# A change to a kernel

A Trainium2 kernel in raw Bass. Each change is traced through the code before it is run; then its result is given, and at the end why.

## The inputs

From the reference program:

~~~python
kernel_name = 'mk_flamingo_gated_d1_seqx_r4_ee61b5'
~~~

The reference program's inputs, by name, type and shape:

~~~text
x: float32 [4, 512, 256]
ctx_1024: float32 [4, 512, 256]
g_xattn: float32 [1]
g_ffn: float32 [1]
L0_xattn_W_proj: float32 [256, 256]
L0_xattn_b_proj: float32 [256]
L0_ffn_Wg: float32 [8, 256]
L0_ffn_W1: float32 [8, 512, 256]
L0_ffn_W2: float32 [8, 512, 256]
L0_ffn_W3: float32 [8, 256, 512]
~~~

## The kernel

This version passes the check below. Parts that the changes do not touch are left out, as marked.

~~~python
from contextlib import ExitStack
import numpy as np
import concourse.bass as bass
from concourse import mybir
F32 = mybir.dt.float32
BF16 = mybir.dt.bfloat16
F16 = mybir.dt.float16
U32 = mybir.dt.uint32
I32 = mybir.dt.int32
ALU = mybir.AluOpType
ACT = mybir.ActivationFunctionType
AX = mybir.AxisListType
P = 128
B, T, D = 4, 512, 256
H, HD, WINDOW = 16, 16, 64
E, FI, TOPK = 8, 512, 2
NTOK = B * T
TPB = T // P
NT = NTOK // P
DB, FB = D // P, FI // P
# ... lines 21 to 24 left out
PARTS = 6 * HD
ROWS = PARTS + 3
GROUP = 4
NG = H // GROUP
SLOTS_OF = (((0, 1, 2), (3, 5), (4,)), ((2, 3, 4), (1, 5), (0,)))
NEG = -1e30
REGION = NTOK + P
NTILES = NTOK * TOPK // P + E - 1
# ... lines 33 to 37 left out
STAGES = (0, 1, 2, 0, 1, 2, 0, 1, 3, 4, 5, 6, 2, 0, 1, 3)
def stage_of(i):
    n = i - E
    before = [m for m in range(n) if STAGES[m] == STAGES[n]]
# ... lines 42 to 56 left out
SHEADS = [(0, 3), (3, 3), (6, 2)]
NS = DB * len(SHEADS)
def max_unit(i):
    half, i = divmod(i, NS * TPB // 2)
# ... lines 61 to 63 left out
def constants():
# ... lines 65 to 67 left out
    for kind in range(3):
# ... lines 69 to 92 left out
    c[:, C_P] = p
    pad = np.zeros((E + SPARE, P, ROW), np.float32)
# ... lines 95 to 116 stand in the diff
            if b + 1 < B and first <= v:
                due = min(NS * TPB, -(-NS * TPB * (v + 1 - first) // (last - first)))
            banks = [("smax", b + 1, u) for u in range(taken, due)]
            taken = due
# ... lines 121 to 133 left out
            elif b > 0:
                steps.append(("pv", b - 1, 4 * NG - 1))
                steps.append(("yout", b - 1, NG - 1))
            steps += banks[2:]
# ... lines 138 to 147 stand in the diff
                    if SCANS[i] == (b, v):
                        steps.append(("wscan", i))
# ... lines 150 to 153 left out
            else:
                steps += {0: [("wturn",)], 1: [("wcast",)]}.get(v, [])
                if 2 <= v < 4 * NG - 1:
# ... lines 157 to 163 stand in the diff
    steps.append(("yout", B - 1, NG - 1))
    b = B - 1
    highs, lows = iter(range(splits, NCHUNKS)), iter(range(splits, NCHUNKS))
    last = ["high", ("yturn", b, NG - 1), "high", ("ynorm", b, NG - 1), ("pturn", b, 0), ("pturn", b, 1), "high", "low", "low",
            ("proj", b, 0), "high", "low", ("proj", b, 1), ("ln2", b), "high", "low", ("xn2", b), "high", "low", ("gturn", b, 0),
            ("gturn", b, 1), "high", ("gate", b, 0), ("gate", b, 1), ("top2", b, 0), ("gates", b, 0), ("rank", b, 0),
            "high", "low", ("scores2", b), ("top2", b, 1), ("gates", b, 1), ("rank", b, 1), ("send", b, 0),
            ("send", b, 1), ("table",)]
    for step in last:
# ... lines 173 to 175 left out
def routed(b, part):
    if b == B - 1:
# ... lines 178 to 193 stand in the diff
        def bank(name, n=1):
            return stack.enter_context(nc.psum_tensor(name, [P, 512 * n], F32))
        def sem(name):
            return stack.enter_context(nc.semaphore(name))
        CF, CB = sb("CF", [P, NCF]), sb("CB", [P, NCB], BF16)
        X = sb("X", [P, NT, D])
        C = sb("C", [P, 2, TPB, D])
        VA = sb("VA", [P, 2, TPB, H, 2 * HD])
        XN = sb("XN", [P, TPB, DB, HD, H // DB])
        PART = sb("PART", [P, 2, 3, DB, T], BF16)
        RES = sb("RES", [P, DB, T])
        QS = sb("QS", [P, 2, H, T], BF16)
        KS = sb("KS", [P, 2, H, T], BF16)
# ... lines 207 to 209 left out
        WRAW = W1S[:, 1:1 + E, :]
        WP, WG, BT = sb("WP", [P, DB, D]), sb("WG", [P, DB, E]), sb("BT", [P, D])
        YS = sb("YS", [P, T])
        YN = sb("YN", [P, TPB, D])
        YR = sb("YR", [P, TPB, GROUP])
# ... lines 215 to 221 stand in the diff
        VE2, RS2 = sb("VE2", [P, TPB]), sb("RS2", [P, TPB])
        GT = sb("GT", [P, 2])
# ... lines 224 to 242 left out
        UP = sb("UP", [P, 3], I32)
        DOWN = sb("DOWN", [P, 3])
# ... lines 245 to 251 stand in the diff
        WF = [W1S[:, :, :].rearrange("p e i -> p (e i)").bitcast(F16),
              KS[:, :, :, :].rearrange("p a h t -> p (a h t)").bitcast(F16),
# ... lines 254 to 268 left out
        PT = [bank("PT0"), bank("PT1")]
        PS = [bank("PS0"), bank("PS1")]
        PK = [bank("PK0"), bank("PK1")]
        PY = bank("PY")
        PM = bank("PM")
        tail = {("pturn", B - 1, 0): PT[0], ("pturn", B - 1, 1): PT[1], ("proj", B - 1, 0): PS[0],
# ... lines 275 to 277 left out
        for half in range(2):
            tail["pturn", B - 2, half] = tail["gturn", B - 2, half] = PT[half]
# ... lines 280 to 289 stand in the diff
        x_in = [sem(f"x_in{b}") for b in range(B)]
        ctx_in_ready = [sem(f"ctx_in{b}") for b in range(B)]
        small_in, pad_in, spare_out = (sem(n) for n in (
            "small_in", "pad_in", "spare_out"))
        ones_in, w_in, cb_in = sem("ones_in"), sem("w_in"), sem("cb_in")
        setup_done, tanh_done, bias_done = sem("setup_done"), sem("tanh_done"), sem("bias_done")
        pool_step, dve_step, act_step = sem("pool_step"), sem("dve_step"), sem("act_step")
        var_ready, rstd_ready, var2_ready, rstd2_ready = (sem(n) for n in (
            "var_ready", "rstd_ready", "var2_ready", "rstd2_ready"))
        ct_in = [sem(f"ct_in{b}") for b in range(B)]
# ... lines 300 to 306 stand in the diff
        k_ready, exp_ready, pv_done = sem("k_ready"), sem("exp_ready"), sem("pv_done")
        y_out = sem("y_out")
        pm_full, pm_free = sem("pm_full"), sem("pm_free")
        xn2_ready, sel_ready, pos_ready, sent = sem("xn2_ready"), sem("sel_ready"), sem("pos_ready"), sem("sent")
        rows_copied = sem("rows_copied")
        diff_ready, ediff_ready = sem("diff_ready"), sem("ediff_ready")
        ends_ready = sem("ends_ready")
        w_raw_in = [sem(f"w_raw_in{e}") for e in range(E)]
        stage_in = [sem(f"stage_in{i}") for i in range(max(STAGES) + 1)]
        w_scanned, w_power, em_ready, scales_ready, w_high, w_low = (sem(n) for n in (
            "w_scanned", "w_power", "em_ready", "scales_ready", "w_high", "w_low"))
        gates_ready = sem("gates_ready")
        xhigh_ready, xlow_ready = sem("xhigh_ready"), sem("xlow_ready")
        table_ready, tile_admitted = sem("table_ready"), sem("tile_admitted")
        xt_in = [sem(f"xt_in{i}") for i in range(4)]
        xg_in = [sem(f"xg_in{i}") for i in range(8)]
        ht_in = [sem(f"ht_in{i}") for i in range(4)]
        f_h1, f_sil, f_h2, f_hs, f_high, f_low, f_y, f_yo = (sem(n) for n in (
            "f_h1", "f_sil", "f_h2", "f_hs", "f_high", "f_low", "f_y", "f_yo"))
        f_gate, f_cross = sem("f_gate"), sem("f_cross")
        x_out, silu_loaded = sem("x_out"), sem("silu_loaded")
        f_added = [sem("f_added0"), sem("f_added1")]
# ... lines 329 to 331 left out
        def raw(i):
            w, e = SPLIT_ORDER[i]
            return WRAW[:, e, :] if w == 0 else STAGE[stage_of(i)[0]]
        def keys_of(t, j):
# ... lines 336 to 358 stand in the diff
            for e in experts:
                row = queue.value_load(PPOS[0:1, e:e + 1], min_val=e * REGION, max_val=e * REGION + NTOK)
                queue.dma_start(xs[bass.ds(row, P), :], PAD[:, e, :]).then_inc(spare_out, 16)
        @block.sync
        def _(sp):
            def load_x(b):
                sp.dma_start(X[:, b * TPB:(b + 1) * TPB, :], x[b * T:(b + 1) * T, :].rearrange(
                    "(t p) d -> p t d", p=P)).then_inc(x_in[b], 16)
            def load_ctx(b):
                sp.dma_start(C[:, b % 2, :, :], ctx_in[b * T:(b + 1) * T, :].rearrange(
                    "(t p) d -> p t d", p=P)).then_inc(ctx_in_ready[b], 16)
            def load_turned(b):
                sp.dma_start(CT[:, :, :], ctx_t[:, :, b * T:(b + 1) * T]).then_inc(ct_in[b], 16)
            load_x(0)
            sp.dma_start(CF[:, :], cst[:, :]).then_inc(const_in, 16)
            load_turned(0)
            sp.dma_start(CB[:, :].bitcast(I32), cstb[:, :]).then_inc(cb_in, 16)
            for step in steps:
                if step[0] == "wload":
                    i = step[1]
                    sp.wait_ge(w_scanned, i - E + 1)
                    sp.dma_start(WRAW[:, i % E], (w2, w3, w1)[i // E][:, i % E].rearrange(
# ... lines 381 to 387 stand in the diff
                    w, e = SPLIT_ORDER[i]
                    if w == 0:
# ... lines 390 to 395 stand in the diff
                    elif stage >= 3:
                        sp.wait_ge(pv_done, 16 * B)
                    sp.dma_start(STAGE[stage], (w1, w2, w3)[w][:, e].rearrange(
# ... lines 399 to 442 stand in the diff
            sp.wait_ge(table_ready, 1)
            sp.wait_ge(sent, 16 * NT * TOPK)
            sp.wait_ge(spare_out, 16 * (1 + E))
            def row_of(j):
                return sp.value_load(TX[0:1, 0, j:j + 1], min_val=0, max_val=(E * REGION + (SPARE - 1) * P))
            def load(j, row):
                sp.dma_start_transpose(XT[:, j % 4, :, :, :].rearrange("p s b t -> p (s b) t"),
                                       xs[bass.ds(row, P), 0:D].bitcast(F16)).then_inc(xt_in[j % 4], 16)
            def turn_h(j):
                if j >= 4:
                    sp.wait_ge(f_y, j - 3)
                sp.wait_ge(f_low, j + 1)
# ... lines 455 to 467 left out
        def _(pool):
            done = [0]
            def chain(ins):
                done[0] += 1
                ins.then_inc(pool_step, 1)
                pool.wait_ge(pool_step, done[0])
# ... lines 474 to 477 left out
            for step in steps:
                kind = step[0]
                if kind == "ln1":
                    b = step[1]
                    pool.wait_ge(var_ready, b + 1)
# ... lines 483 to 502 stand in the diff
                    pool.wait_ge(xn_ready, 4 * (b + 1))
                    pool.wait_ge(bias_done, 1)
# ... lines 505 to 513 left out
                elif kind == "gturn" and step[2] == 1:
                    b = step[1]
                    pool.wait_ge(xlow_ready, b + 1)
                    pool.tensor_copy(XRH[1][:, :, D:2 * D], XRH[0][:, :, D:2 * D]).then_inc(rows_copied, 1)
# ... lines 518 to 528 left out
            def scatter(j):
                before = pool.value_load(TX[0:1, 2, j:j + 1], min_val=16, max_val=16 * NTILES) if j else None
# ... lines 531 to 533 left out
                if j:
                    pool.wait_ge(f_added[(j + 1) % 2], before)
# ... lines 536 to 543 left out
        def _(act):
            for step in steps:
# ... lines 546 to 559 stand in the diff
                    else:
                        act.wait_ge(q_turned, 4 * (b + 1))
# ... lines 562 to 568 stand in the diff
                    act.wait_ge(small_in, 16 * 3)
# ... lines 570 to 576 stand in the diff
                elif kind == "score":
                    b, v, pair = step[1:]
                    kt, n = v % 4, 16 * b + v
# ... lines 580 to 583 left out
                    act.wait_ge(k_ready, 2 * n + pair + 1)
# ... lines 585 to 588 left out
                elif kind == "yout":
                    b, g = step[1:]
# ... lines 591 to 597 stand in the diff
                    act.wait_ge(xn2_ready, 4 * (b + 1))
                    nc.scalar.activation(XRH[k][:, :, 0:D], XN2, ACT.Copy, scale=X_SCALE).then_inc(xhigh_ready, 1)
                elif kind == "whigh":
# ... lines 601 to 604 left out
                    if i == E:
                        act.wait_ge(k_ready, 32 * (B - 1))
                    if i == 2 * E:
                        act.wait_ge(k_ready, 32 * B)
# ... lines 609 to 657 left out
        def _(dve):
            done = [0]
            use = [0]
# ... lines 661 to 690 left out
            for step in steps:
# ... lines 692 to 702 left out
                elif kind == "xn":
# ... lines 704 to 706 left out
                    if b:
                        dve.wait_ge(q_turned, 4 * b)
                    for t in range(TPB):
                        nc.vector.tensor_scalar(
                            XN[:, t, :, :, :], X[:, 4 * b + t, :].rearrange("p (h b c) -> p b c h", b=DB, h=H // DB),
                            MV[:, b, t, 0:1], RS[:, b, t:t + 1], ALU.subtract, ALU.mult).then_inc(xn_ready, 1)
# ... lines 713 to 719 stand in the diff
                        dve.wait_ge(parts_ready[1 - side], 2 * b + 2 * side)
                    one, two, three = (PART[:, side, part, :, :] for part in range(3))
# ... lines 722 to 727 left out
                    nc.vector.tensor_copy(two, RES[:, :, :]).then_inc(parts_ready[side], 1)
                    dve.wait_ge(parts_ready[side], 2 * b + 1)
                    nc.vector.tensor_tensor(three, RES[:, :, :], two, ALU.subtract).then_inc(parts_ready[side], 1)
# ... lines 731 to 749 left out
                elif kind == "mturn":
# ... lines 751 to 754 left out
                    nc.vector.tensor_copy(MT[:, b % 2, :], PM[0:3 * H, 0:T // 2].bitcast(BF16)
                                          ).then_inc(pm_free, 1)
                elif kind == "ynorm":
# ... lines 758 to 771 stand in the diff
                elif kind == "proj":
                    b, half = step[1:]
# ... lines 774 to 776 left out
                    nc.vector.scalar_tensor_tensor(
                        out=X[:, i:i + 2, :], in0=bank_of(step)[:, :].rearrange("p (t d) -> p t d", t=2), scalar=TG[:, 0:1],
                        in1=X[:, i:i + 2, :], op0=ALU.mult, op1=ALU.add).then_inc(pm_free, 1)
                    dve.wait_ge(pm_free, use[0])
# ... lines 781 to 787 left out
                    chain(last)
                    nc.vector.tensor_scalar(VE2[:, :], MV2[:, :, 1], EPS, None, ALU.add).then_inc(var2_ready, 1)
# ... lines 790 to 796 stand in the diff
                        nc.vector.tensor_scalar(XN2[:, t, :], X[:, 4 * b + t, :], MV2[:, t, 0:1],
                                                RS2[:, t:t + 1], ALU.subtract, ALU.mult).then_inc(xn2_ready, 1)
                elif kind == "wscan":
                    i = step[1]
                    dve.wait_ge(w_raw_in[i % E], 16 * (i // E + 1))
# ... lines 802 to 840 left out
                elif kind in ("gate", "scores2"):
                    if kind == "scores2":
                        step = ("gate", B - 1, 1)
                    b, half = step[1:]
# ... lines 845 to 923 left out
            def gate(j):
# ... lines 925 to 933 left out
            for j in range(NTILES + 3):
                if j < NTILES:
                    product(j)
                    gate(j)
                if j >= 3:
# ... lines 939 to 950 stand in the diff
            idle = {("pv", B - 1, 4 * NG - 1): (3, PK[0]), ("yturn", B - 1, NG - 1): (3, PK[0]),
                    ("pturn", B - 1, 1): (3, PK[0]), ("proj", B - 1, 1): (26, PK[0]), ("gturn", B - 1, 1): (3, PS[0])}
            pe.wait_ge(const_in, 16)
            for before, step in zip([None] + steps, steps + [None]):
# ... lines 955 to 958 left out
                kind = step[0]
                if kind == "qturn":
# ... lines 961 to 968 stand in the diff
                            last = nc.tensor.transpose(PT[blk][:, t * P:(t + 1) * P],
                                                       XN[:, t, blk, :, :].rearrange("p c h -> p (c h)"), ident)
                        last.then_inc(q_turned, 1)
                elif kind == "smax":
                    b, (t, heads) = step[1], max_unit(step[2])
                    if step == ("smax", 0, 0):
                        pe.wait_ge(cb_in, 16)
# ... lines 976 to 986 stand in the diff
                    i = NS * TPB * b + step[2]
                    nh = len(heads)
                    bank_, taken = max_bank(i)
                    if taken > 0:
                        pe.wait_ge(max_taken, taken)
# ... lines 992 to 1003 left out
                                                    start=False, stop=True, skip_group_check=True)
                    last.then_inc(s_ready, 1)
# ... lines 1006 to 1023 stand in the diff
                    b, v, pair = step[1:]
                    g, kt, n = v // 4, v % 4, 16 * b + v
# ... lines 1026 to 1031 left out
                    if n >= 1:
                        pe.wait_ge(exp_ready, 2 * n + pair - 1)
                    bank_ = PK[pair][:, 0:2 * w].rearrange("p (h q) -> p h q", h=2)
                    nc.tensor.matmul(bank_, ident_b,
# ... lines 1036 to 1042 stand in the diff
                    last.then_inc(k_ready, 1)
                elif kind == "pv":
                    b, v = step[1:]
                    g, kt, n = v // 4, v % 4, 16 * b + v
                    lo, hi, _ = queries_of(kt)
                    pe.wait_ge(exp_ready, 2 * n + 2)
                    if v == 0:
                        pe.wait_ge(v_ready, b + 1)
                        if b == 0:
                            pe.wait_ge(setup_done, 4)
                    if kt == 0 and n > 0:
# ... lines 1054 to 1082 stand in the diff
                            c = (t * DB + blk) * P
                            last = nc.tensor.transpose(bank_of(step)[:, c:c + P], src[:, blk * P:(blk + 1) * P], ident)
                    last.then_inc(pm_full, 1)
# ... lines 1086 to 1097 stand in the diff
                            last = nc.tensor.matmul(bank_of(step)[:, t * n:(t + 1) * n], ts_of(step)[:, t, blk, :], w[:, blk, :],
                                                    start=(blk == 0), stop=(blk == DB - 1))
                    last.then_inc(pm_full, 1)
                elif kind == "rank":
# ... lines 1102 to 1111 stand in the diff
                    nc.tensor.matmul(bank_[:, 0:n], CB[:, C_ONE:C_ONE + P],
                                     AC[:, t0:t1, :].rearrange("p t e -> p (t e)"),
# ... lines 1114 to 1118 left out
            def products(bank_, turned, blocks, w, e, n, done):
# ... lines 1120 to 1124 left out
                last.then_inc(done, 1)
# ... lines 1126 to 1134 left out
            def hidden(j, r, e):
                pe.wait_ge(xt_in[r % 4], 4 * (j - r % 4) + 16)
                products(P1[r % 2], XT[:, r % 4], DB, 0, e, FI, f_h1)
                products(P2[r % 2], XT[:, r % 4], DB, 1, e, FI, f_h2)
# ... lines 1139 to 1145 stand in the diff
            pe.wait_ge(w_low, NCHUNKS)
            first = [expert(j) for j in range(3)]
# ... lines 1148 to 1206 left out
~~~

## The check

Each version is built for the chip and then run in the instruction-level simulator with its race detector on. The run must end, and the outputs must be finite and agree with the reference within bounds. A version can fail by a data race, a semaphore race, a deadlock, NaN or inf, wrong values, a read of memory that it has not written, or a refusal by the build. The simulator fills memory that was never written with NaN and refuses most reads of bytes that still belong to an earlier tile. The race detector takes semaphore waits and drains, with what follows from them, as order. Queue order serves between TensorE's matmuls and transposes, except in the row-tile case below; on another engine it does not order a compute instruction's write after an earlier compute instruction's read, whatever the distance. It also counts as data races, when nothing orders them, two engines on one PSUM bank and 32-partition quadrant, reads included; two matmuls from different row tiles of one tiling mode into one bank and quadrant; and two Pool instructions in which different Q7 cores both read or both write the same 16 partitions, the cores being counted from each operand's start partition. A wait on an engine's compute instruction covers its earlier compute instructions. Most reads of SBUF or PSUM bytes last written under another tensor's name are refused, padding included.

## Change 1, to the kernel above

~~~diff
--- before.py
+++ after.py
@@ -95,22 +95,28 @@
     spare = np.maximum(np.arange(E + SPARE) - E + 1, 0)
     pad[:, :, D] = (NTOK + spare[:, None] * P + p[None, :]).astype(np.int32).view(np.float32)
     return c, np.ascontiguousarray(cb), pad
-SCAN_UNIT = ((10, 11, 12, 13, 14, 15), (0, 0, 1, 1, 2, 2, 3, 3, 4), (0, 0, 1, 1, 2, 2, 3, 3, 4))
+SCAN_UNIT = ((8, 9, 10, 11, 12, 13, 14, 15), (2, 6, 11, 12, 13, 14, 14, 15), (2, 4, 6, 7, 9, 10, 12, 13))
 SCANS = [(b, v) for b, units in enumerate(SCAN_UNIT) for v in units]
-PREPARE = {2: ["ln1"], 12: ["xn"], 13: ["kpart1", "qturn", "xbias"], 14: ["ksplit", "qpart1"], 15: ["qsplit"]}
+PREPARE = ({7: ["kpart1", "ln1"], 8: ["ksplit", "xn"], 9: ["qturn", "xbias"], 10: ["qpart1"], 11: ["qsplit"], 12: ["even"]},
+           {4: ["kpart1", "ln1"], 5: ["ksplit", "xn"], 8: ["qturn"], 9: ["qpart1"], 10: ["qsplit"], 11: ["even"],
+            12: ["xbias"]})
+def heads_of(g):
+    first = DB * GROUP * (g % 2) + g // 2
+    return range(first, first + DB * GROUP - 1, DB)
 def prepare(b, names):
-    made = {"kpart1": ("part1", b, 0), "ksplit": ("split", b, 0), "qpart1": ("part1", b, 1), "qsplit": ("split", b, 1)}
+    made = {"even": ("stack", b, 0), "kpart1": ("part1", b, 0), "ksplit": ("split", b, 0), "qpart1": ("part1", b, 1), "qsplit": ("split", b, 1)}
     return [made.get(name, (name, b)) for name in names]
 def schedule():
-    steps = [("ln1", 0), ("xn", 0), ("qturn", 0), ("part1", 0, 0), ("split", 0, 0), ("stack", 0, 0), ("part1", 0, 1),
-             ("split", 0, 1), ("stack", 0, 1), ("vcopy", 0), ("part1", 1, 0), ("split", 1, 0), ("stack", 1, 0)]
-    steps += [("smax", 0, u) for u in range(NS * TPB)]
-    steps += [("mrow", 0), ("mturn", 0), ("ln1", 1), ("xn", 1), ("bias",)]
-    second = {1: [("qturn", 1)], 2: [("part1", 1, 1), ("split", 1, 1), ("stack", 1, 1), ("vcopy", 1)], 4: [("xbias", 0)],
-              6: [("xbias", 1)]}
+    steps = [("ln1", 0), ("xn", 0), ("qturn", 0), ("part1", 0, 0), ("split", 0, 0), ("part1", 0, 1), ("split", 0, 1),
+             ("stack", 0, 0), ("part1", 1, 0), ("split", 1, 0), ("vcopy", 0)]
+    smax = [("smax", 0, u) for u in range(NS * TPB)]
+    steps += smax[0:10] + [("ln1", 1)] + smax[10:]
+    steps += [("mrow", 0), ("mturn", 0), ("xn", 1), ("qturn", 1), ("part1", 1, 1), ("split", 1, 1), ("stack", 1, 0),
+              ("stack", 1, 1), ("bias",)]
+    second = {4: [("vcopy", 1), ("xbias", 0)], 6: [("xbias", 1)]}
     splits = 0
     for b in range(B):
-        first, last = (6, 13) if b == 0 else (5, 13)
+        first, last = (5, 13) if b == 0 else (0, 12)
         taken = 0
         for v in range(4 * NG):
             due = taken
@@ -138,10 +144,10 @@
             if b > 0:
                 steps += post(b - 1, v)
             if 2 <= b + 1 < B and v == 0:
-                steps += [("stack", b + 1, 0), ("stack", b + 1, 1), ("vcopy", b + 1)]
+                steps += [("stack", b + 1, 1), ("vcopy", b + 1)]
             if b + 1 < B and v == last - 1:
                 steps.append(("mrow", b + 1))
-            if b + 1 < B and v == last:
+            if b + 1 < B and v == 13:
                 steps.append(("mturn", b + 1))
             if b < B - 1:
                 for i in range(NCHUNKS):
@@ -157,7 +163,7 @@
                     steps.append(("whigh", splits))
                     splits += 1
             if b + 2 < B:
-                steps += prepare(b + 2, PREPARE.get(v, []))
+                steps += prepare(b + 2, PREPARE[b].get(v, []))
             if b == 0:
                 steps += second.get(v, [])
     steps.append(("pv", B - 1, 4 * NG - 1))
@@ -178,16 +184,24 @@
         return TPB // 2 * part, TPB // 2 * (part + 1), b + part
     return 0, TPB, b
 def post(b, v):
-    steps = [[], [("yturn", b, NG - 1), ("ynorm", b, NG - 1)], [("pturn", b, 0)], [("proj", b, 0), ("pturn", b, 1)],
-             [("proj", b, 1)], [("ln2", b)], [("xn2", b)], [("gturn", b, 0)], [("gate", b, 0)], [("gturn", b, 1)],
-             [("gate", b, 1)], [("top2", b, 0)], [("rank", b, 0), ("gates", b, 0), ("send", b, 0)]]
+    steps = [[], [("yturn", b, NG - 1), ("ynorm", b, NG - 1)], [("pturn", b, 0), ("pturn", b, 1)],
+             [("proj", b, 0), ("proj", b, 1)], [("ln2", b)], [("xn2", b)], [("gturn", b, 0), ("gturn", b, 1)],
+             [("gate", b, 0), ("gate", b, 1)], [("top2", b, 0)], [("rank", b, 0), ("gates", b, 0), ("send", b, 0)]]
+    if b == B - 2:
+        steps = [[], [("yturn", b, NG - 1), ("ynorm", b, NG - 1)], [("pturn", b, 0)], [("proj", b, 0), ("pturn", b, 1)],
+                 [("proj", b, 1)], [("ln2", b)], [("xn2", b)], [("gturn", b, 0)], [("gate", b, 0)], [("gturn", b, 1)],
+                 [("gate", b, 1)], [("top2", b, 0)], [("rank", b, 0), ("gates", b, 0), ("send", b, 0)]]
     return steps[v] if v < len(steps) else []
 def build(nc, x, ctx_in, ctx_t, g_xattn, g_ffn, wp, bp, wg, w1, w2, w3, cst, cstb, pad, ones, out, xs):
     steps = schedule()
-    pm_use = {}
+    pm_use, freed = {}, {}
+    counts = {"pm_free": 0, "ts_ready": 0}
     for step in steps:
         if step[0] in ("wturn", "wcast", "mturn", "yturn", "pturn", "proj", "gturn", "gate", "rank"):
             pm_use[step] = len(pm_use) + 1
+            by = "ts_ready" if step[0] in ("pturn", "gturn") and step[1] < B - 2 else "pm_free"
+            counts[by] += 1
+            freed[step] = counts[by]
     with ExitStack() as stack:
         def sb(name, shape, dt=F32):
             return stack.enter_context(nc.sbuf_tensor(name, shape, dt))
@@ -215,7 +229,7 @@
         TS = sb("TS", [P, 2, DB, P])
         XR = sb("XR", [P, TPB, TOPK, ROW])
         XRH = [XR[:, :, k, 0:D].bitcast(F16) for k in range(TOPK)]
-        XN2 = XN[:, :, :, :, :].rearrange("p t b c h -> p t (b c h)")
+        XN2 = sb("XN2", [P, TPB, D])[:, :, :]
         ST1, MV = sb("ST1", [P, TPB, 6]), sb("MV", [P, B, TPB, 2])
         ST2, MV2 = sb("ST2", [P, TPB, 6]), sb("MV2", [P, TPB, 2])
         VE, RS, HALF = sb("VE", [P, 2, TPB]), sb("RS", [P, B, TPB]), sb("HALF", [P, TPB])
@@ -245,7 +259,8 @@
         PPOS = sb("PPOS", [1, E], I32)
         CNT, TIL, END = sb("CNT", [P, E]), sb("TIL", [P, E], I32), sb("END", [P, E])
         TILF, ONE8 = sb("TILF", [P, E]), sb("ONE8", [P, E])
-        PAST, BEF = sb("PAST", [1, NTILES, E]), sb("BEF", [1, NTILES, E])
+        late = XN[0:1, :, :, :, :].rearrange("p t b c h -> p (t b c h)")
+        PAST, BEF = (late[:, NTILES * E * i:NTILES * E * (i + 1)].rearrange("p (j e) -> p j e", e=E) for i in range(2))
         TE, TB, TR = sb("TE", [1, NTILES]), sb("TB", [1, NTILES]), sb("TR", [1, NTILES])
         TX, TN = sb("TX", [1, 3, NTILES], I32), sb("TN", [1, NTILES], I32)
         XG = sb("XG", [P, NTILES, 2])
@@ -280,10 +295,16 @@
             tail["proj", B - 2, half] = tail["gate", B - 2, half] = PS[half]
         tail_ts = [TS, RES[:, :, :].rearrange("p b t -> p (b t)")[:, 0:2 * D].rearrange(
             "p (t b q) -> p t b q", t=2, b=DB)]
+        turns = {}
+        for b in range(B - 2):
+            turns["pturn", b, 0] = turns["proj", b, 1] = turns["gturn", b, 1] = PT[0]
+            turns["pturn", b, 1] = turns["gturn", b, 0] = turns["gate", b, 1] = PT[1]
         def bank_of(step):
-            return tail.get(step, PM)
+            return tail.get(step, turns.get(step, PM))
         def ts_of(step):
-            return tail_ts[step[2]] if step in tail else TS
+            if step[1] >= B - 2:
+                return tail_ts[step[2]]
+            return TS if step[2] == 0 else C[:, step[1] % 2, 0:2, :].rearrange("p t (b q) -> p t b q", b=DB)
         P1, P2 = [PT[0], PS[0]], [PT[1], PS[1]]
         PYO = [PY, PM]
         const_in = sem("const_in")
@@ -300,7 +321,8 @@
         xn_ready, q_turned, v_ready, x_biased = sem("xn_ready"), sem("q_turned"), sem("v_ready"), sem("x_biased")
         part1_ready = [sem("k_part1_ready"), sem("q_part1_ready")]
         parts_ready = [sem("k_parts_ready"), sem("q_parts_ready")]
-        stack_in, half_in = [sem("k_stack_in"), sem("q_stack_in")], sem("q_half_in")
+        stack_in = [[sem("k_even_in"), sem("k_odd_in")], [sem("q_even_in"), sem("q_odd_in")]]
+        first_in, ts_ready = sem("k_first_in"), sem("ts_ready")
         s_ready, max_taken = sem("s_ready"), sem("max_taken")
         mrow_ready = sem("mrow_ready")
         mrow_in = [sem("mrow_in0"), sem("mrow_in1")]
@@ -336,23 +358,23 @@
             lo = P * t + QUAD * j - WINDOW
             return max(0, -lo), min(BAND, T - lo), lo
         def max_bank(i):
-            return (PS + PT)[i % 4], i - 3
+            return PS[i % 2], i - 1
         def queries_of(kt):
             lo, hi = max(0, P * kt - WINDOW), min(T, P * kt + P + WINDOW)
             return lo, hi, lo - (P * kt - WINDOW)
-        def stack_part(queue, b, side, part, slots, half=None):
+        def stack_part(queue, b, side, part, slots, half):
             if part == 0:
                 queue.wait_ge(part1_ready[side], b + 1)
             else:
                 queue.wait_ge(parts_ready[side], 2 * b + part)
-            into, taken = (KS, QS)[side][:, b % 2, :, :], PART[:, side, part, :, :]
-            done = stack_in[side] if half != 0 else half_in
             for slot in slots:
-                if half is None:
-                    queue.dma_start(into[slot:PARTS:PARTS // HD].rearrange("p h t -> p (h t)"),
-                                    taken.rearrange("p b t -> p (b t)")).then_inc(done, 16)
-                else:
-                    queue.dma_start(into[slot:PARTS:PARTS // HD, half:H:DB, :], taken[:, half, :]).then_inc(done, 16)
+                queue.dma_start((KS, QS)[side][slot:PARTS:PARTS // HD, b % 2, half:H:DB, :],
+                                PART[:, side, part, half, :]).then_inc(stack_in[side][half], 16)
+        def stacks_landed(engine, b, side, half):
+            if side == 0:
+                engine.wait_ge(first_in, 96)
+            if side == 1 or b > 0:
+                engine.wait_ge(stack_in[side][half], 96 * (b + side))
         def pad_rows(queue, experts):
             queue.wait_ge(pad_in, 16)
             queue.wait_ge(ends_ready, 1)
@@ -381,7 +403,8 @@
                         "p b i -> p (b i)")).then_inc(w_raw_in[i % E], 16)
                 elif step[0] == "wturn":
                     for side in range(2):
-                        sp.wait_ge(stack_in[side], 96 * B)
+                        for half in range(2):
+                            stacks_landed(sp, B - 1, side, half)
                     sp.dma_start(PAD[:, :, :], pad[0:E].rearrange("e p r -> p e r")).then_inc(pad_in, 16)
                 elif step[0] == "whigh":
                     i = step[1]
@@ -390,6 +413,8 @@
                         continue
                     if i == E:
                         sp.wait_ge(v_ready, B)
+                        sp.wait_ge(ts_ready, freed["gturn", B - 3, 1])
+                        sp.wait_ge(pm_free, freed["gate", B - 3, 1])
                     stage, _, before = stage_of(i)
                     if before is not None:
                         sp.wait_ge(w_low, before + 1)
@@ -399,44 +424,58 @@
                         "p b i -> p (b i)")).then_inc(stage_in[stage], 16)
                 if step[0] == "split" and step[2] == 0 and step[1] + 1 < B:
                     b = step[1]
-                    if b > 0:
+                    if b > 1:
                         sp.wait_ge(parts_ready[0], 2 * b + 1)
                         load_turned(b + 1)
-                elif step == ("stack", 0, 1):
+                elif step == ("stack", 0, 0):
+                    for part, slots in enumerate(SLOTS_OF[0]):
+                        if part == 0:
+                            sp.wait_ge(part1_ready[0], 1)
+                        else:
+                            sp.wait_ge(parts_ready[0], part)
+                        for slot in slots:
+                            sp.dma_start(KS[slot:PARTS:PARTS // HD, 0, :, :].rearrange("p h t -> p (h t)"),
+                                         PART[:, 0, part, :, :].rearrange("p b t -> p (b t)")).then_inc(first_in, 16)
                     for half in range(2):
                         for part, slots in enumerate(SLOTS_OF[1]):
                             if part:
                                 stack_part(sp, 0, 1, part, slots, half)
-                    load_x(1)
                     sp.wait_ge(parts_ready[0], 1)
                     load_turned(1)
+                    load_x(1)
                     load_ctx(0)
                     sp.dma_start(KS[PARTS:ROWS, :, :, :].rearrange("p a h t -> p (a h t)").bitcast(I32), ones
                                  ).then_inc(ones_in, 16)
                     sp.dma_start(GT[:, 0:1], g_xattn.partition_broadcast(P)).then_inc(small_in, 16)
                     sp.dma_start(GT[:, 1:2], g_ffn.partition_broadcast(P)).then_inc(small_in, 16)
                     sp.dma_start(BT[:, :], bp.partition_broadcast(P)).then_inc(small_in, 16)
+                    for half in range(2):
+                        for part, slots in enumerate(SLOTS_OF[0]):
+                            stack_part(sp, 1, 0, part, slots, half)
                 elif step[0] == "stack":
-                    b, side = step[1:]
+                    b, half = step[1:]
                     if b >= 2:
-                        sp.wait_ge(k_ready, 32 * (b - 1))
-                    for part, slots in enumerate(SLOTS_OF[side]):
-                        stack_part(sp, b, side, part, slots)
-                    if (b, side) == (1, 0):
+                        sp.wait_ge(k_ready, 32 * (b - 2) + 16 * (half + 1))
+                    for side in range(1 if b == 1 else 0, 2):
+                        for part, slots in enumerate(SLOTS_OF[side]):
+                            stack_part(sp, b, side, part, slots, half)
+                    if (b, half) == (1, 1):
+                        load_x(2)
+                        load_turned(2)
                         load_ctx(1)
-                        load_x(2)
+                        for e in range(E):
+                            sp.dma_start(WRAW[:, e], w2[:, e].rearrange("p b i -> p (b i)")).then_inc(w_raw_in[e], 16)
                         sp.dma_start(WP[:, :, :], wp).then_inc(w_in, 16)
                         sp.dma_start(WG[:, :, :], wg).then_inc(w_in, 16)
-                    if (b, side) == (1, 1):
-                        for e in range(E):
-                            sp.dma_start(WRAW[:, e], w2[:, e].rearrange("p b i -> p (b i)")).then_inc(w_raw_in[e], 16)
                         for later in range(3, B):
                             load_x(later)
+                        sp.wait_ge(v_ready, 1)
+                        load_ctx(2)
                         sp.dma_start(xs[E * REGION:E * REGION + SPARE * P, :],
                                      pad[E:E + SPARE].rearrange("e p r -> (e p) r")).then_inc(spare_out, 16)
                 elif step[0] == "mturn":
                     b = step[1]
-                    if b + 2 < B:
+                    if 0 < b and b + 2 < B:
                         sp.wait_ge(v_ready, b + 1)
                         load_ctx(b + 2)
             pad_rows(sp, range(E // 2))
@@ -483,20 +522,21 @@
                     pool.tensor_tensor(RS[:, b, :], VE[:, b % 2, :], HALF[:, :], ALU.pow).then_inc(rstd_ready, 1)
                 elif kind == "vcopy":
                     b = step[1]
+                    pool.wait_ge(ctx_in_ready[b], 16)
                     if b == 0:
                         pool.memset(VA[:, :, :, :, HD:2 * HD], 1.0).then_inc(setup_done, 1)
-                    pool.wait_ge(ctx_in_ready[b], 16)
                     if b >= 2:
                         pool.wait_ge(pv_done, 16 * (b - 1))
                     pool.tensor_copy(VA[:, b % 2, :, :, 0:HD], C[:, b % 2, :, :].rearrange(
                         "p t (h c) -> p t h c", h=H)).then_inc(v_ready, 1)
-                elif step == ("split", 1, 0):
-                    pool.wait_ge(part1_ready[0], 2)
-                    pool.wait_ge(parts_ready[1], 2)
+                elif kind == "split" and step[2] == 0 and step[1] > 0:
+                    b = step[1]
+                    pool.wait_ge(part1_ready[0], b + 1)
+                    pool.wait_ge(parts_ready[1], 2 * b)
                     one, two, three = (PART[:, 0, part, :, :] for part in range(3))
                     chain(pool.tensor_tensor(RES[:, :, :], CT[:, :, :], one, ALU.subtract))
                     pool.tensor_copy(two, RES[:, :, :]).then_inc(parts_ready[0], 1)
-                    pool.wait_ge(parts_ready[0], 3)
+                    pool.wait_ge(parts_ready[0], 2 * b + 1)
                     pool.tensor_tensor(three, RES[:, :, :], two, ALU.subtract).then_inc(parts_ready[0], 1)
                 elif kind == "xbias":
                     b = step[1]
@@ -546,14 +586,14 @@
                 kind = step[0]
                 if kind in ("pturn", "gturn") and step[1] < B - 2:
                     act.wait_ge(pm_full, pm_use[step])
-                    nc.scalar.activation(TS[:, :, :, :], PM[:, :].rearrange("p (t b q) -> p t b q", t=2, b=DB),
-                                         ACT.Copy).then_inc(pm_free, 1)
+                    if step[2] == 1:
+                        act.wait_ge(v_ready, step[1] + 3)
+                    nc.scalar.activation(ts_of(step)[:, :, :, :], bank_of(step)[:, :].rearrange(
+                        "p (t b q) -> p t b q", t=2, b=DB), ACT.Copy).then_inc(ts_ready, 1)
                 if kind == "part1":
                     b, side = step[1:]
-                    if b:
-                        act.wait_ge(stack_in[side], 96 * b)
-                    if (b, side) == (1, 1):
-                        act.wait_ge(half_in, 96)
+                    for half in range(2 if b else 0):
+                        stacks_landed(act, b - 1, side, half)
                     if side == 0:
                         act.wait_ge(ct_in[b], 16)
                         nc.scalar.activation(PART[:, 0, 0, :, :], CT[:, :, :], ACT.Copy).then_inc(part1_ready[0], 1)
@@ -562,7 +602,7 @@
                         for blk in range(DB):
                             last = nc.scalar.activation(PART[:, 1, 0, blk, :], PT[blk][:, :], ACT.Copy)
                         last.then_inc(part1_ready[1], 1)
-                elif step == ("stack", 0, 1):
+                elif step == ("stack", 0, 0):
                     for half in range(2):
                         stack_part(act, 0, 1, 0, SLOTS_OF[1][0], half)
                 elif kind == "mrow" and step[1] == 0:
@@ -570,7 +610,7 @@
                     nc.scalar.activation(TG[:, :], GT[:, :], ACT.Tanh).then_inc(tanh_done, 1)
                 elif kind == "mturn":
                     b = step[1]
-                    act.wait_ge(pm_free, pm_use[step])
+                    act.wait_ge(pm_free, freed[step])
                     if b >= 2:
                         act.wait_ge(k_ready, 32 * (b - 1))
                     act.dma_start(QS[PARTS:ROWS, b % 2, :, :], MT[:, b % 2, :]).then_inc(mrow_in[b % 2], 16)
@@ -591,7 +631,7 @@
                     act.wait_ge(pv_done, 16 * b + 4 * g + 4)
                     if b + g > 0:
                         before = 4 * b + g - 1
-                        act.wait_ge(pm_free, pm_use["yturn", before // NG, before % NG])
+                        act.wait_ge(pm_free, freed["yturn", before // NG, before % NG])
                     nc.scalar.activation(YS[:, :], PY[:, :], ACT.Copy).then_inc(y_out, 1)
                 elif kind == "gturn":
                     b, k = step[1:]
@@ -713,7 +753,7 @@
                 elif kind == "bias":
                     dve.wait_ge(tanh_done, 1)
                     nc.vector.tensor_scalar(BT[:, :], BT[:, :], TG[:, 0:1], None, ALU.mult).then_inc(bias_done, 1)
-                elif kind == "split" and step != ("split", 1, 0):
+                elif kind == "split" and (step[2] == 1 or step[1] == 0):
                     b, side = step[1:]
                     dve.wait_ge(part1_ready[side], b + 1)
                     if 2 * b + side:
@@ -758,14 +798,13 @@
                     b, g = step[1:]
                     pm_used()
                     y = PM[:, :].rearrange("p (t h c) -> p t h c", t=TPB, h=GROUP)
+                    own = YN[:, :, :].rearrange("p t (k e c) -> p t k e c", e=DB, c=HD)[
+                        :, :, GROUP * (g % 2):GROUP * (g % 2 + 1), g // 2, :]
                     chain(nc.vector.reciprocal(YR[:, :, :], y[:, :, :, HD]))
                     nc.vector.tensor_tensor(
-                        YN[:, :, g * 64:(g + 1) * 64].rearrange("p t (h c) -> p t h c", h=GROUP),
-                        y[:, :, :, 0:HD], YR[:, :, :].unsqueeze(3).to_broadcast([P, TPB, GROUP, HD]),
+                        own, y[:, :, :, 0:HD], YR[:, :, :].unsqueeze(3).to_broadcast([P, TPB, GROUP, HD]),
                         ALU.mult).then_inc(pm_free, 1)
-                elif kind in ("pturn", "gturn") and step[1] < B - 2:
-                    use[0] += 1
-                elif kind in ("pturn", "gturn"):
+                elif kind in ("pturn", "gturn") and step[1] >= B - 2:
                     pm_used()
                     nc.vector.tensor_copy(ts_of(step)[:, :, :, :], bank_of(step)[:, :].rearrange("p (t b q) -> p t b q", t=2, b=DB)
                                           ).then_inc(pm_free, 1)
@@ -790,7 +829,6 @@
                 elif kind == "xn2":
                     b = step[1]
                     dve.wait_ge(rstd2_ready, b + 1)
-                    dve.wait_ge(q_turned, 4 * min(b + 3, B))
                     if b >= 1:
                         dve.wait_ge(sent, 16 * TOPK * TPB * b)
                     for t in range(TPB):
@@ -939,12 +977,11 @@
                     gated(j - 3)
         @block.tensor
         def _(pe):
-            use, last_use = [0], [0]
-            def pm_take():
+            last_use = [0]
+            def pm_take(step):
                 if last_use[0]:
                     pe.wait_ge(pm_free, last_use[0])
-                use[0] += 1
-                last_use[0] = use[0]
+                last_use[0] = freed[step]
             def keep_warm(n, bank_=PY):
                 for _ in range(n):
                     nc.tensor.matmul(bank_[:, :], ident_b, CB[:, 0:512], start=True, stop=True)
@@ -961,8 +998,9 @@
                     b = step[1]
                     if b:
                         pe.wait_ge(parts_ready[1], 2 * b - 1)
-                    if b:
-                        pe.wait_ge(max_taken, NS * TPB * b)
+                    if b >= 3:
+                        pe.wait_ge(ts_ready, freed["gturn", b - 3, 1])
+                        pe.wait_ge(pm_free, freed["gate", b - 3, 1])
                     for t in range(TPB):
                         pe.wait_ge(xn_ready, 4 * b + t + 1)
                         for blk in range(DB):
@@ -976,11 +1014,11 @@
                         keep_warm(6)
                         pe.wait_ge(parts_ready[1], 2)
                         keep_warm(10)
-                        pe.wait_ge(half_in, 96)
-                    if step[2] == 0:
-                        pe.wait_ge(stack_in[0], 96 * (b + 1))
-                    if step[2] == (0 if b else NS * TPB // 2):
-                        pe.wait_ge(stack_in[1], 96 * (b + 1))
+                    if step[2] % (NS * TPB // 2) == 0:
+                        for side in range(2):
+                            stacks_landed(pe, b, side, step[2] // (NS * TPB // 2))
+                    if b == 0:
+                        keep_warm(1)
                     mask = CB[:, C_MS + BAND * (0 if t == 0 else 2 if t == TPB - 1 else 1):][:, 0:BAND]
                     left = 2 * QUAD if t == 0 else QUAD
                     right = BAND - (2 * QUAD if t == TPB - 1 else QUAD)
@@ -1006,18 +1044,18 @@
                 elif kind == "mturn":
                     b = step[1]
                     pe.wait_ge(mrow_ready, b + 1)
-                    pm_take()
+                    pm_take(step)
                     for t in range(TPB):
                         last = nc.tensor.transpose(PM[0:3 * H, 64 * t:64 * (t + 1)].bitcast(BF16),
                                                    MS[:, t, :, :].rearrange("p a h -> p (a h)"), ident_b)
                     last.then_inc(pm_full, 1)
                 elif kind == "wturn":
                     pe.wait_ge(w_power, 1)
-                    pm_take()
+                    pm_take(step)
                     nc.tensor.transpose(PM[0:3, 0:P], WE[:, :].bitcast(F32), ident).then_inc(pm_full, 1)
                 elif kind == "wcast":
                     pe.wait_ge(em_ready, 1)
-                    pm_take()
+                    pm_take(step)
                     nc.tensor.matmul(PM[:, 0:3], CF[0:3, F_ONE:F_ONE + P], DG[:, :], start=True,
                                      stop=True).then_inc(pm_full, 1)
                 elif kind == "score":
@@ -1036,7 +1074,7 @@
                                      CB[:, C_MT + c0:C_MT + c0 + w].unsqueeze(1).to_broadcast([P, 2, w]),
                                      start=True, stop=False, skip_group_check=True)
                     for h in range(2):
-                        hh = GROUP * g + 2 * pair + h
+                        hh = heads_of(g)[2 * pair + h]
                         last = nc.tensor.matmul(bank_[:, h, :], KS[0:ROWS, b % 2, hh, kt * P:(kt + 1) * P],
                                                 QS[0:ROWS, b % 2, hh, lo:hi], start=False, stop=(h == 1),
                                                 skip_group_check=True)
@@ -1054,29 +1092,28 @@
                         pe.wait_ge(y_out, 4 * b + g)
                     for h in range(GROUP):
                         last = nc.tensor.matmul(PY[QUAD * h:QUAD * (h + 1), lo:hi],
-                                                VA[:, b % 2, kt, GROUP * g + h, :],
+                                                VA[:, b % 2, kt, heads_of(g)[h], :],
                                                 PR[:, n % P_BUFS, h, 0:hi - lo], start=(kt == 0),
                                                 stop=(kt == TPB - 1), skip_group_check=True)
                     last.then_inc(pv_done, 1)
                 elif kind == "yturn":
                     b, g = step[1:]
                     pe.wait_ge(y_out, 4 * b + g + 1)
-                    pm_take()
+                    pm_take(step)
                     for t in range(TPB):
                         last = nc.tensor.transpose(PM[:, P * t:P * (t + 1)], YS[:, P * t:P * (t + 1)], ident)
                     last.then_inc(pm_full, 1)
                 elif kind in ("pturn", "gturn"):
                     b, half = step[1:]
                     if kind == "pturn":
-                        pe.wait_ge(pm_free, pm_use["yturn", b, NG - 1])
-                    elif b == B - 1:
-                        pe.wait_ge(xn2_ready, 4 * b + 2 * half + 2)
+                        pe.wait_ge(pm_free, freed["yturn", b, NG - 1])
+                        if b + 2 < B:
+                            pe.wait_ge(parts_ready[1], 2 * (b + 2) + 1)
                     else:
-                        pe.wait_ge(xn2_ready, 4 * (b + 1))
-                    if step in tail:
-                        use[0] += 1
-                    else:
-                        pm_take()
+                        pe.wait_ge(xn2_ready, 4 * b + (2 * half + 2 if b == B - 1 else 4))
+                        if b < B - 2:
+                            pe.wait_ge(ts_ready, freed["pturn", b, 1])
+                            pe.wait_ge(pm_free, freed["proj", b, 1])
                     for t in range(2):
                         src = YN[:, 2 * half + t, :] if kind == "pturn" else XN2[:, 2 * half + t, :]
                         for blk in range(DB):
@@ -1086,12 +1123,10 @@
                 elif kind in ("proj", "gate"):
                     if step in (("proj", 0, 0), ("gate", 0, 0)):
                         pe.wait_ge(w_in, 32)
-                    if step in tail:
-                        use[0] += 1
-                        turn = ("pturn" if kind == "proj" else "gturn", step[1], step[2])
-                        pe.wait_ge(pm_free, pm_use[turn])
-                    else:
-                        pm_take()
+                    turn = ("pturn" if kind == "proj" else "gturn", step[1], step[2])
+                    pe.wait_ge(ts_ready if step[1] < B - 2 else pm_free, freed[turn])
+                    if bank_of(step) is PM and step not in tail:
+                        pm_take(step)
                     w, n = (WP, D) if kind == "proj" else (WG, E)
                     for t in range(2):
                         for blk in range(DB):
@@ -1102,10 +1137,8 @@
                     t0, t1, before = routed(*step[1:])
                     bank_, n = bank_of(step), (t1 - t0) * E
                     pe.wait_ge(sel_ready, before + 1)
-                    if step in tail:
-                        use[0] += 1
-                    else:
-                        pm_take()
+                    if step not in tail:
+                        pm_take(step)
                     nc.tensor.matmul(bank_[:, 0:n], CB[:, C_UP:C_UP + P],
                                      AB[:, t0:t1, :].rearrange("p t e -> p (t e)"),
                                      start=True, stop=False, skip_group_check=True)
@@ -1139,7 +1172,7 @@
             def outputs(j, r, e):
                 pe.wait_ge(ht_in[r % 4], 4 * (j - r % 4) + 16)
                 output_products(PYO[r % 2], HT[r % 4], e)
-            pe.wait_ge(pm_free, use[0])
+            pe.wait_ge(pm_free, counts["pm_free"])
             pe.wait_ge(table_ready, 1)
             pe.wait_ge(sent, 16 * NT * TOPK)
             keep_warm(8)
~~~

### Trace

1. Inventory, in diff order.
- Schedule: new SCAN_UNIT and PREPARE, `heads_of`, an "even" stack step; the smax windows become (5,13) and (0,12); mturn moves to v == 13.
- `post`: pturn, proj, gturn and gate pairs share a step for b < 2. `freed` and `counts` split pm_free from ts_ready.
- XN2 gets its own tensor; PAST and BEF become views of XN.
- `turns` places b = 0, 1 on PT0/PT1/PM. `ts_of` uses TS or C. stack_in becomes [side][half], plus first_in. max_bank uses PS only.
- SP: stack order, CT/X/C loads, stage wait. Pool: vcopy wait order, all K splits from b = 1.
- ACT: ts_ready, landed waits. DVE: `own` view, one removed `use[0] += 1`, a removed q_turned wait. PE: `pm_take(step)`, new waits, head order.

2. Do the stack counts match? Each `stack_part` over SLOTS_OF has 3+2+1 slots, so 6 DMAs and 96 increments per (b, side, half). K of b=0 goes to first_in: six DMAs, 96. K of b=1 brings stack_in[0][half] to 96 = 96*(1+0); b=3 needs 288 = 96*3. Q of b=0 has three slots from SP and three from ACT: 96 = 96*(0+1). Could the next batch's increments meet an earlier wait? `part1` for b waits `stacks_landed(act, b - 1, side, half)` for both halves before part1_ready, and every part-0 DMA of b waits on that; the later parts depend on it too. The sums and order hold.

3. Are KS/QS overwritten early? heads_of gives g=0: 0,2,4,6; g=1: 8..14 even; g=2: 1,3,5,7; g=3: 9..15 odd. Even heads are finished after v=7, when k_ready is 32*b0+16. Stack (2,0) waits 32*0+16 = 16, stack (2,1) waits 32, stack (3,0) waits 48, (3,1) 64. The smax of the same old batch precedes its scores on PE, so that wait covers it.

4. Does PE read a half before it lands? smax unit 0 and unit 12 each wait for their half, both sides. max_unit's head lists are partly left out, but its `divmod(i, NS * TPB // 2)` returns half first. Batch 2's unit 0 stands at b=1 v=0; its even stack was queued at b=0 v=12. The odd one is queued at b=1 v=0 behind k_ready 32, all of whose scores are earlier on PE. No circular wait arises.

5. CT and RES. load_turned(1) follows parts_ready[0] >= 1. load_turned(2), in stack (1,1), follows the wait for parts_ready[0] >= 3 made by `stack_part(sp, 1, 0, 1, ...)`. load_turned(3) waits 5. Each comes after the subtract that reads CT. Pool's K split b waits parts_ready[1] >= 2*b, so Q split b-1 has left RES; DVE's Q split waits parts_ready[0] >= 2b+2.

6. Start-up deadlock? SP in stack (0,0) issues first_in DMAs, Q parts, load_turned(1), load_x(1), load_ctx(0), then blocks on part1 (1,0). ACT needs first_in 96 and ct_in[1], both already issued. Pool then splits K of 1 before vcopy 0, and needs parts_ready[1] = 2 from DVE. In stack (1,1), v_ready 1 needs only ctx 0. It advances.

7. XN to PE to reuse. xn(2) at b=0 v=8 waits q_turned 8. qturn(2) at v=9 waits parts_ready[1] >= 3, past Q split 1's read of PT. qturn(3) at b=1 v=8 adds gturn(0,1) and gate(0,1), posted at v=6 and v=7. The max_taken wait may go, since smax uses `PS[i % 2]` only; waiting for i-1 covers its previous user i-2.

8. PT in post. pturn(0,*) waits parts_ready[1] >= 5, Q split 2 past PT. proj(0,0) goes to PM. proj(0,1) goes to PT0 after ts_ready of pturn(0,1), so ACT has read both banks. gturn(0,0) takes PT1 and gturn(0,1) PT0, after pm_free of proj(0,1). gate(0,1) takes PT1 after ts_ready of gturn(0,1). pturn(1,*) waits parts_ready[1] >= 7. For b=2, yturn's pm_free lies beyond gate(1,1), and gate(1,*) waited on ts_ready. No two engines meet on a bank here.

9. The C alias: can ACT overwrite ctx data? post(0) writes C[:, 0, 0:2] after v_ready 3, that is after vcopy(2); no later ctx load goes to slot 0. post(1) writes slot 1 after v_ready 4, past load_ctx(3) and vcopy(3). ACT's next write, gturn, waits on pm_full of gturn, later than proj's reads. The stage DMAs add v_ready B, ts_ready and gate(1,1) waits. Pool's vcopy(2) is at b=1 v=0, before ACT's wait at v=2, so it does not stall for ever.

10. PM counts. PE's pm_take stores freed[step]; DVE's `dve.wait_ge(pm_free, use[0])` in proj now needs use[0] to count DVE frees only, which is what removing the ACT increment gives. But pm_full still counts every step. Does `pm_used` wait on pm_full by use[0]? Its body is left out. If it did, proj(0,0) would wait two too low. The DVE "scores2" branch re-labels itself as `("gate", B - 1, 1)`, which suggests that gate is consumed after rank(b,0), out of step order; a running count would then not fit pm_full, so an index by step is plausible. The printed lines show no fault.

11. YN: 256 = k8·e2·c16, head 2k+e. g=3 selects k 4..7, e=1: heads 9,11,13,15, equal to heads_of(3). `own` is [P,4,4,16], as in0.

12. XN2 before write: gturn(b-1)'s PE read is covered by DVE's gate(b-1) step; ACT's copy by `sent`. PAST/BEF need 2*39*8 = 624 elements of 1024 in XN. PE's last XN read is qturn(3), which part1(3,1) and then Q split 3 on DVE put in order. Who writes PAST is left out, but the name stays one tensor. Space grows by 4096-2496 = 1600 bytes; the total cannot be formed.

13. Schedule totals: 8+8+8 = 24 scans, as the old 6+9+9. smax for b=1 at v=11 gives due = 24, before mrow at v=11; b=0 reaches 24 at v=12. mturn at 13 follows. VE slots alternate and xn waits on rstd before reuse.

14. Weighing: no printed line gives a race, a deadlock or wrong values. The riskiest new access is ACT writing the projection's transpose into C, closed by `act.wait_ge(v_ready, step[1] + 3)`. What stays open is pm_used's pm_full index; if it counts by use[0], a data race on the proj bank would come first. The forecast is a pass.

Verdict before the run: it passes the check (chance of passing: 73 in 100).

### Result

The version passed the check. It also gave the right result on a Trainium2 chip.

## Why change 1 passed

A near version failed with a data race:

~~~text
RaceCondition: Single-core race (core 0)
WRITE(C) without proper synchronization with prior op READ(C) which is PE instruction #1536, but this WRITE is only synchronized with PE instructions through #1413. The current op is SDMA packets on HWDGE queue of SP (qSPDynamicHW) engines 0,1,2,3,4,5,6,7,8,9,10,11,12,13,14,15 (#131 on engine 0).
Prior Instruction I-6641 :  PE Matmult wait:S[ts_ready]>=6 out=[dt.float32@PT0_set:[[512, 128], [1, 256]]] in=[dt.float32@WP_set:[[512, 128], [1, 256]], dt.float32@C_set+1024:[[2048, 128], [1, 128]]] start_tensor_calc=True stop_tensor_calc=False tile_size=(128, 128) tile_position=(0, 0) 
[cut]
~~~

From that version to this one:

~~~diff
--- before.py
+++ after.py
@@ -414,4 +414,6 @@
                     if i == E:
                         sp.wait_ge(v_ready, B)
+                        sp.wait_ge(ts_ready, freed["gturn", B - 3, 1])
+                        sp.wait_ge(pm_free, freed["gate", B - 3, 1])
                     stage, _, before = stage_of(i)
                     if before is not None:
~~~

`ts_of` now places half 1 of the turned rows for batches 0 and 1 in `C[:, step[1] % 2, 0:2, :]`. That gives `C` a late PE reader. Before the first staged load at `i == E`, the near version's SP waited only `sp.wait_ge(v_ready, B)`. That wait covers Pool's copies out of `C`, not PE's batch 1 matmuls that read it.

The message fits the second projection of batch 1. Its operands are `WP` and `C`, its output is PT0, and its wait is `ts_ready>=6`, the count of `("pturn", 1, 1)`. The late write is an SDMA write on SP's queue, likely a staged weight load into `C`. The `STAGE` definition is not printed.

This version adds waits on `freed["gturn", B - 3, 1]` (ts_ready 8) and `freed["gate", B - 3, 1]`. The first puts ACT's last write to `C` before the load. The second is met only after DVE has consumed `gate(1,1)`. PE issues that gate after `proj(1,1)`, and it is the last reader of the alias. By the check's rule, a wait on an engine's compute instruction covers its earlier compute instructions, so every PE read of `C` is then ordered.

The trace in hindsight. Step 9 decided it: it found ACT and PE using `C` and listed the stage load's "ts_ready and gate(1,1) waits", but did not say what they prevent. Step 14 then named only the `v_ready` wait as closing the alias. That wait guards ACT's write against Pool's copy and does not guard PE's read against SP's load. Step 1 is wrong that mturn moves to v == 13: it stood at `v == last`, and the old `last` was 13 for every b, so it stays there. Step 9 is loose in listing `v_ready` B among the added waits, since that line is unchanged. Recounted: 96 per half, k_ready 16/32/48/64, 24 smax units, 624 of 1024 elements and 1600 bytes all hold. Step 10 rested on the left-out body of `pm_used`, step 4 partly on unprinted lines of `max_unit`, and step 12 on who writes `PAST`. The pass settles these doubts for the check.

To carry over. When a change lends a buffer to a new reader, list every later DMA that refills that buffer and check that its issuing queue waits on the new reader's last use, not only on the old reader's semaphore.
